# A change to a kernel

A Trainium2 kernel in Tile for eight cores. Each change is traced through the code before it is run; then its result is given, and at the end why.

## The inputs

From the reference program:

~~~python
kernel_name = 'mk_prb_d1_jaxref_r4_48e697'
_drawn_inputs = setup_float32
def setup_float32(seed: int=0):
    np.random.seed(seed)
    _w = jnp.asarray
    def _L0_attn_setup():
        import jax, jax.numpy as jnp
        import numpy as np
        B, N, D = (4, 1024, 256)
        H, F = (16, 128)
        HD = D // H
        key = jax.random.key(0)
        k1, k2, k3, k4, k5 = jax.random.split(key, 5)
        x = jax.random.normal(k1, (B, N, D), dtype=jnp.float32)
        W_qkv = jax.random.normal(k2, (3 * D, D), dtype=jnp.float32) * np.sqrt(2.0 / D)
        proj = jax.random.normal(k3, (H, HD, F), dtype=jnp.float32) / np.sqrt(HD)
        W_out = jax.random.normal(k4, (D, D), dtype=jnp.float32) * np.sqrt(2.0 / D)
        b_out = jnp.zeros((D,), dtype=jnp.float32)
        return {'x': x, 'W_qkv': W_qkv, 'proj': proj, 'W_out': W_out, 'b_out': b_out}
    _L0_attn_in = _L0_attn_setup()
    def _L0_ffn_setup():
        import jax, jax.numpy as jnp
        import numpy as np
        from jax import lax
        D = 256
        H = 1024
        E = 8
        TOPK = 2
        key = jax.random.key(0)
        ks = jax.random.split(key, 7)
        s = 0.02
        return {'x': jax.random.normal(ks[0], (2, 512, D), dtype=jnp.float32), 'W1': jax.random.normal(ks[1], (E, D, H), dtype=jnp.float32) * s, 'b1': jnp.zeros((E, H), dtype=jnp.float32), 'W2': jax.random.normal(ks[2], (E, H, D), dtype=jnp.float32) * s, 'b2': jnp.zeros((E, D), dtype=jnp.float32), 'Wr': jax.random.normal(ks[3], (D, E), dtype=jnp.float32) * s, 'br': jnp.zeros((E,), dtype=jnp.float32)}
    _L0_ffn_in = _L0_ffn_setup()
    _d = {'L0_attn_x': _L0_attn_in['x'], 'L0_attn_W_qkv': _L0_attn_in['W_qkv'], 'L0_attn_proj': _L0_attn_in['proj'], 'L0_attn_W_out': _L0_attn_in['W_out'], 'L0_attn_b_out': _L0_attn_in['b_out'], 'L0_ffn_W1': _L0_ffn_in['W1'], 'L0_ffn_b1': _L0_ffn_in['b1'], 'L0_ffn_W2': _L0_ffn_in['W2'], 'L0_ffn_b2': _L0_ffn_in['b2'], 'L0_ffn_Wr': _L0_ffn_in['Wr'], 'L0_ffn_br': _L0_ffn_in['br']}
    _x0 = _d['L0_attn_x']
    _d['L0_attn_x'] = jax.random.normal(jax.random.fold_in(jax.random.key(0), 1), (8, 512, 256), dtype=_x0.dtype)
    del _x0
    return _d
def setup_float32(seed=0):
    import zlib
    import numpy as np
    out = dict(_drawn_inputs(seed))
    spreads = {'L0_attn_b_out': (0.0, 0.1),
     'L0_ffn_b1': (0.0, 0.319),
     'L0_ffn_b2': (0.0, 0.1),
     'L0_ffn_br': (0.0, 0.1)}
    factors = {'L0_attn_proj': 3.951}
    for name, (base, spread) in spreads.items():
        noise = np.random.default_rng([zlib.crc32(name.encode()), seed]).standard_normal(out[name].shape)
        drawn = base * np.exp(spread * noise) if base else spread * noise
        out[name] = jnp.asarray(drawn.astype(out[name].dtype))
    for name, factor in factors.items():
        out[name] = (out[name] * factor).astype(out[name].dtype)
    return out
def setup_inputs():
    return {k: jnp.asarray(v).astype(jnp.bfloat16) for k, v in setup_float32(0).items()}
~~~

## The kernel

This version passes the check below.

~~~python
import numpy as np
import ml_dtypes
from concourse import mybir
import concourse.bass as bass
from concourse.libnrt import PhysicalAddress, get_dma_mask_from_physical, logical_to_physical_core_id
F32 = mybir.dt.float32
BF16 = mybir.dt.bfloat16
F16 = mybir.dt.float16
I32 = mybir.dt.int32
U32 = mybir.dt.uint32
ET = mybir.EngineType
AF = mybir.ActivationFunctionType
ALU = mybir.AluOpType
AX = mybir.AxisListType
ALLM = ("core_a", "core_b", "hbm")
NOSYNC = mybir.DependencyInfo(mybir.DependencyClass.NoSync, mybir.DependencyReason.SCHED_ONLY)
NB = 12
NX = 16
NS = NB * 128
ROW = 260
class InOrder:
    def __init__(self, tc, eng):
        self.tc, self.eng = tc, eng
    def __getattr__(self, name):
        call = getattr(self.eng, name)
        def run(*args, **kw):
            self.last = self.tc.keep_in_program_order(call(*args, **kw))
            return self.last
        return run
def input_shard_spec():
    return {"L0_attn_x": (ALLM, None, None)}
def kernel(tc, ins, outs):
    nc = tc.nc
    pe, dve, act, pool = (InOrder(tc, e) for e in (nc.tensor, nc.vector, nc.scalar, nc.gpsimd))
    out = outs[0]
    x_d = ins["L0_attn_x"]
    wqkv_d, proj_d = ins["L0_attn_W_qkv"], ins["L0_attn_proj"]
    wout_d, bout_d = ins["L0_attn_W_out"], ins["L0_attn_b_out"]
    w1_d, b1_d = ins["L0_ffn_W1"], ins["L0_ffn_b1"]
    w2_d, b2_d = ins["L0_ffn_W2"], ins["L0_ffn_b2"]
    wr_d, br_d = ins["L0_ffn_Wr"], ins["L0_ffn_br"]
    cb = np.zeros((128, 128 + 128 + 272), np.float32)
    cb[:, 0:128] = np.eye(128)
    cb[:, 128:256] = np.triu(np.ones((128, 128)), 1)
    bm = np.zeros((128, 4, 4, 17))
    for j in range(4):
        bm[32 * j:32 * j + 16, :, j, :] = 1.0
    cb[:, 256:528] = bm.reshape(128, 272)
    cb_d = nc.inline_tensor(cb.astype(ml_dtypes.bfloat16))
    it_d = nc.inline_tensor(np.broadcast_to(np.arange(512), (128, 512)).astype(np.float16))
    cf = np.zeros((128, 305), np.float32)
    cf[:, 0:128] = np.repeat(np.arange(16), 8)[None]
    cf[:, 128:136] = np.repeat(128 * np.arange(4), 2)[None]
    cf[:, 136:144] = 1025 + 64 * np.arange(8)
    cf[:, 144:152] = -1088 - 64 * np.arange(8)
    cf[:, 152:208] = np.tile(64.0 * np.arange(1, 8), 8)
    cf[:, 208:272] = np.tril(np.ones((8, 8)), -1).reshape(-1)
    cf[:, 272] = np.arange(128) // 8
    cf[:, 273:297] = np.stack([np.zeros(12), np.r_[np.arange(8), np.zeros(4)]], 1).reshape(-1)
    cf[:, 297:305] = np.arange(128)[:, None] % 8 == np.arange(8)[None]
    cf_d = nc.inline_tensor(cf)
    with tc.sbuf_pool(name="const", bufs=1) as cp, \
         tc.sbuf_pool(name="work", bufs=4) as wp, \
         tc.sbuf_pool(name="w1x", bufs=5) as xp, \
         tc.tile_pool(name="dram", bufs=1, space=bass.MemoryType.DRAM) as dp, \
         tc.psum_pool(name="phi", bufs=2) as pphi, \
         tc.psum_pool(name="mm", bufs=2) as pmm, \
         tc.psum_pool(name="acc", bufs=1) as pacc:
        warm = cp.tile([128, 512], BF16, name="warm")
        nc.gpsimd.memset(warm[:], 0.0)
        x_sb = cp.tile([128, 4, 256], BF16, name="x_sb")
        nc.sync.dma_start(out=x_sb[:], in_=x_d[0].rearrange("(i p) d -> p i d", p=128))
        cbs = cp.tile([128, 528], BF16, name="cbs")
        nc.scalar.dma_start(out=cbs[:], in_=cb_d[:, :])
        idn, triu, bmask = cbs[:, 0:128], cbs[:, 128:256], cbs[:, 256:528].rearrange("p (g f) -> p g f", g=4)
        wq_sb = cp.tile([128, 6, 256], BF16, name="wq_sb")
        wq_v = wqkv_d.rearrange("(r p) d -> p r d", p=128)
        nc.sync.dma_start(out=wq_sb[:], in_=wq_v)
        big = []
        def load(out, in_):
            d = nc.sync.dma_start(out=out, in_=in_)
            tc.keep_in_program_order(d)
            if len(big) > 1:
                tc.add_manual_dep(d.ins, big[-2].ins.name, mybir.DependencyInfo(mybir.DependencyClass.Sync, mybir.DependencyReason.DATA), reason="two in flight")
            big.append(d)
        wr_sb = cp.tile([128, 2, 8], BF16, name="wr_sb")
        nc.scalar.dma_start(out=wr_sb[:], in_=wr_d.rearrange("(c p) e -> p c e", p=128))
        br_sb = cp.tile([1, 8], BF16, name="br_sb")
        nc.scalar.dma_start(out=br_sb[:], in_=br_d[None, :])
        proj_sb = cp.tile([128, 4, 128], BF16, name="proj_sb")
        nc.gpsimd.memset(proj_sb[:], 0.0)
        cfs = cp.tile([128, 305], F32, name="cfs")
        nc.scalar.dma_start(out=cfs[:], in_=cf_d[:, :])
        pj = proj_d.rearrange("(g j) d f -> j d g f", j=4)
        for j in range(4):
            nc.sync.dma_start(out=proj_sb[32 * j:32 * j + 16, :, :], in_=pj[j])
        proj_bd = cp.tile([128, 4, 4, 128], BF16, name="proj_bd")
        nc.gpsimd.memset(proj_bd[:], 0.0)
        w1_sb = cp.tile([128, 8, 2, 1024], BF16, name="w1_sb")
        w2_sb = cp.tile([128, 8, 8, 256], BF16, name="w2_sb")
        for e in range(4):
            load(w1_sb[:, e], w1_d[e].rearrange("(c p) h -> p c h", p=128))
        b1_sb = cp.tile([64, 128], BF16, name="b1_sb")
        nc.sync.dma_start(out=b1_sb[:], in_=b1_d.rearrange("e (m p) -> (e m) p", p=128))
        iotat = cp.tile([128, 512], F16, name="iotat")
        nc.sync.dma_start(out=iotat[:], in_=it_d[:, :])
        wo_sb = cp.tile([128, 2, 256], BF16, name="wo_sb")
        nc.sync.dma_start(out=wo_sb[:], in_=wout_d.rearrange("(r p) d -> p r d", p=128))
        bb_sb = cp.tile([9, 256], BF16, name="bb_sb")
        nc.sync.dma_start(out=bb_sb[0:8, :], in_=b2_d[:, :])
        nc.sync.dma_start(out=bb_sb[8:9, :], in_=bout_d[None, :])
        for e in range(4, 8):
            load(w1_sb[:, e], w1_d[e].rearrange("(c p) h -> p c h", p=128))
        for e in range(8):
            load(w2_sb[:, e], w2_d[e].rearrange("(m p) d -> p m d", p=128))
        xg_t = dp.tile([NS, ROW], BF16, name="xg_d")
        xg_d = xg_t[:, :]
        zero = cp.tile([128, ROW], BF16, name="zero")
        nc.gpsimd.memset(zero[:], 0.0)
        mhalf = cp.tile([128, 4, 1], F32, name="mhalf")
        nc.gpsimd.memset(mhalf[:], -0.5)
        wt = cp.tile([128, 2, 2, 16, 32], BF16, name="wt")
        nc.vector.memset(wt[:], 0.0)
        vext = cp.tile([128, 4, 16, 32], BF16, name="vext")
        nc.vector.memset(vext[:], 0.0)
        nc.vector.memset(vext[:, :, :, 16:17], 1.0)
        vneg = cp.tile([128, 4, 16, 32], BF16, name="vneg")
        nc.gpsimd.memset(vneg[:], 0.0)
        m_bd = cp.tile([128, 4, 4, 32], BF16, name="m_bd")
        nc.gpsimd.memset(m_bd[:], 0.0)
        onesq = cp.tile([128, 128], BF16, name="onesq")
        nc.gpsimd.memset(onesq[:], 1.0)
        wcat = cp.tile([128, 4, 9], BF16, name="wcat")
        nc.gpsimd.memset(wcat[:], 1.0)
        kvw = pacc.tile([128, 1024], F32, name="kvw", tag="acc")
        def keep_warm(n):
            for _ in range(n):
                pe.matmul(kvw[:, 512:1024], lhsT=warm[:, 0:128], rhs=warm[:], start=True, stop=True)
        keep_warm(7)
        qkT = cp.tile([128, 2, 4, 512], BF16, name="qkT")
        wkv = cp.tile([128, 2, 512], BF16, name="wkv")
        def wtrans(r0):
            tp = pmm.tile([128, 2, 2, 128], BF16, name="tp", tag="mm")
            for r in range(2):
                for c in range(2):
                    pe.transpose(out=tp[:, c, r, :], in_=wq_sb[:, r0 + r, c * 128:(c + 1) * 128], identity=idn)
            return tp
        tk = wtrans(2)
        for c in range(2):
            act.copy(wt[:, c, 1, :, 0:16], tk[:, c].rearrange("p r (h d) -> p (r h) d", d=16))
        act.copy(wkv[:, :, 0:256], tk[:].rearrange("p c r f -> p c (r f)"))
        tq = wtrans(0)
        for c in range(2):
            act.copy(wt[:, c, 0, :, 0:16], tq[:, c].rearrange("p r (h d) -> p (r h) d", d=16))
        keep_warm(5)
        tv = wtrans(4)
        act.copy(wkv[:, :, 256:512], tv[:].rearrange("p c r f -> p c (r f)"))
        br4 = cp.tile([1, 4, 8], BF16, name="br4")
        pool.tensor_copy(br4[:], br_sb[:].rearrange("o (i e) -> o i e", i=1).to_broadcast([1, 4, 8]))
        mv = cp.tile([128, 4, 2], F32, name="mv")
        for i in range(4):
            st = wp.tile([128, 6], F32, name="st")
            nc.vector.bn_stats(out=st[:], in_=x_sb[:, i, :])
            nc.vector.bn_aggr(out=mv[:, i, :], in_=st[:])
        rstd = cp.tile([128, 4, 1], F32, name="rstd")
        nc.vector.tensor_scalar(out=rstd[:], in0=mv[:, :, 1:2], scalar1=1e-5, scalar2=None, op0=ALU.add)
        pw = nc.gpsimd.tensor_tensor(out=rstd[:], in0=rstd[:], in1=mhalf[:], op=ALU.pow)
        zf = nc.gpsimd.dma_start(out=xg_d.rearrange("(b p) r -> p b r", p=128), in_=zero[:].rearrange("p (o r) -> p o r", o=1).to_broadcast([128, NB, ROW]))
        tc.add_manual_dep(zf.ins, pw.ins.name, NOSYNC, reason="the loads come first")
        pid_i = cp.tile([128, 8], I32, name="pid_i")
        pay = cp.tile([128, 4, 2, ROW], BF16, name="pay")
        xn = [pay[:, i, 0, 0:256] for i in range(4)]
        for i in range(4):
            dve.tensor_scalar(out=xn[i], in0=x_sb[:, i, :], scalar1=mv[:, i, 0:1],
                              scalar2=rstd[:, i, :], op0=ALU.subtract, op1=ALU.mult)
        for i in range(4):
            pool.tensor_copy(pay[:, i, 1, 0:256], xn[i])
        pool.tensor_copy(pay[:, :, :, 256], cfs[:, 128:136].rearrange("p (i c) -> p i c", i=4))
        pool.iota(pid_i[:], pattern=[[0, 8]], base=0, channel_multiplier=1)
        pool.tensor_copy(pay[:, :, :, 258], pid_i[:].rearrange("p (i c) -> p i c", i=4))
        xnT = cp.tile([128, 2, 512], BF16, name="xnT")
        tp = pmm.tile([128, 2, 512], BF16, name="tp", tag="mm")
        for i in range(4):
            for c in range(2):
                pe.transpose(out=tp[:, c, i * 128:(i + 1) * 128], in_=xn[i][:, c * 128:(c + 1) * 128], identity=idn)
        dve.tensor_copy(xnT[:, 0, :], tp[:, 0, :])
        act.copy(xnT[:, 1, :], tp[:, 1, :])
        keep_warm(2)
        for j in range(4):
            pool.tensor_copy(proj_bd[32 * j:32 * j + 32, :, j, :], proj_sb[32 * j:32 * j + 32, :, :])
        def proj_mm(ps, qk, g):
            for c in range(2):
                pe.matmul(ps, lhsT=wt[:, c, qk, 4 * g:4 * g + 4, :].rearrange("p h d -> p (h d)"), rhs=xnT[:, c, :], start=(c == 0), stop=(c == 1))
        def qk_proj(qk, g, copy=act.copy):
            ps = pmm.tile([128, 512], F32, name="ps", tag="mm")
            proj_mm(ps[:], qk, g)
            copy(qkT[:, qk, g, :], ps[:])
        def nat_proj(lo, dst, ip, copy=act.copy):
            ps = pmm.tile([128, 2, 256], F32, name="ps", tag="mm")
            for ii in range(2):
                i = 2 * ip + ii
                for c in range(2):
                    pe.matmul(ps[:, ii, :], lhsT=xnT[:, c, i * 128:(i + 1) * 128], rhs=wkv[:, c, lo:lo + 256], start=(c == 0), stop=(c == 1))
            copy(dst[:, 2 * ip:2 * ip + 2, :, 0:16].rearrange("p i h d -> p (i h) d"), ps[:].rearrange("p i (h d) -> p (i h) d", d=16))
        units = []
        def phi_mm(u):
            ps = pphi.tile([128, 2, 512], F32, name="pb", tag="phi")
            if u < 8:
                g, ip = divmod(u, 2)
                for ii in range(2):
                    i = 2 * ip + ii
                    pe.matmul(ps[:, ii, :], lhsT=qkT[:, 1, g, i * 128:(i + 1) * 128], rhs=proj_bd[:, g].rearrange("p j f -> p (j f)"), start=True, stop=True)
            else:
                i, gp = divmod(u - 8, 2)
                for gg in range(2):
                    for j in range(4):
                        pe.matmul(ps[:, gg, j * 128:(j + 1) * 128], lhsT=proj_bd[:, 2 * gp + gg, j, :], rhs=qkT[:, 0, 2 * gp + gg, i * 128:(i + 1) * 128],
                                  start=True, stop=True)
            units.append((ps, wp.tile([128, 2, 512], BF16, name="e"), wp.tile([128, 2, 512], BF16, name="t")))
        def clamp(u, on_act=False):
            ps, e, t = units[u]
            if on_act:
                act.activation(t[:], ps[:], AF.Relu, scale=-1.0)
            else:
                dve.tensor_scalar(out=t[:], in0=ps[:], scalar1=0.0, scalar2=None, op0=ALU.min)
        def expo(u, neg=False):
            act.activation(units[u][1][:], units[u][2][:], AF.Exp, scale=-1.0 if neg else 1.0)
        first = set(range(4))
        def kv_mm(u, neg=False):
            g, ip = divmod(u, 2)
            _, e, t = units[u]
            for w, vv in ((t, vext if neg else vneg), (e, vext)):
                for ii in range(2):
                    for j in range(4):
                        pe.matmul(kvw[32 * j:32 * j + 32, g * 128:(g + 1) * 128], lhsT=vv[:, 2 * ip + ii, 4 * g + j, :], rhs=w[:, ii, j * 128:(j + 1) * 128],
                                  start=(j in first), stop=False, skip_group_check=True, tile_position=(0, 32 * j))
                        first.discard(j)
        ats = {}
        def at_mm(u):
            i, jp = divmod(u - 8, 2)
            _, e, t = units[u]
            if jp == 0:
                ats[i] = pmm.tile([128, 512], F32, name="at", tag="mm")
            at = ats[i][:, 0:272].rearrange("p (h d) -> p h d", d=17)
            for wi, (w, kk) in enumerate(((t, kvn), (e, kv))):
                for gg in range(2):
                    for j in range(4):
                        h = 8 * jp + 4 * gg + j
                        pe.matmul(at[:, h, :], lhsT=w[:, gg, j * 128:(j + 1) * 128], rhs=kk[:, h * 17:(h + 1) * 17],
                                  start=(jp == 0 and wi == 0 and gg == 0 and j == 0), stop=False, skip_group_check=True)
            if jp == 0:
                return
            for g in range(4):
                pe.matmul(at[:, 4 * g:4 * g + 4, :].rearrange("p h d -> p (h d)"), lhsT=qkT[:, 0, g, i * 128:(i + 1) * 128], rhs=p_bd[:, g, :], start=False, stop=True, skip_group_check=True)
        def norm(i):
            at = ats[i][:, 0:272].rearrange("p (h d) -> p h d", d=17)
            z = wp.tile([128, 16, 1], F32, name="z")
            dve.tensor_scalar(out=z[:], in0=at[:, :, 16:17], scalar1=1e-8, scalar2=None, op0=ALU.add)
            dve.reciprocal(z[:], z[:])
            an = wp.tile([128, 16, 16], BF16, name="an")
            dve.tensor_tensor(out=an[:], in0=at[:, :, 0:16], in1=z[:].to_broadcast([128, 16, 16]), op=ALU.mult)
            ats[i] = (ats[i], an)
        def fin_t(i):
            atb, an = ats[i]
            tp = atb[:, 272:400].bitcast(BF16).rearrange("p (c t) -> p c t", c=2)
            for c in range(2):
                pe.transpose(out=tp[:, c, :], in_=an[:].rearrange("p h d -> p (h d)")[:, c * 128:(c + 1) * 128], identity=idn)
            anT = wp.tile([128, 2, 128], BF16, name="anT")
            act.copy(anT[:], tp)
            ats[i] = anT
        def fin_o(i):
            for c in range(2):
                pe.matmul(acc[:, i, :], lhsT=ats[i][:, c, :], rhs=woT[:, c, :], start=False, stop=False, skip_group_check=True)
            pe.matmul(acc[:, i, :], lhsT=wT[:, i, :], rhs=bb_sb[:], start=False, stop=False, skip_group_check=True)
        lg = pmm.tile([128, 4, 8], F32, name="lg", tag="mm")
        pe.matmul(lg[:].rearrange("p i e -> p (i e)"), lhsT=onesq[0:1, :], rhs=br4[:].rearrange("o i e -> o (i e)"), start=True, stop=False, skip_group_check=True)
        for i in range(4):
            for c in range(2):
                pe.matmul(lg[:, i, :], lhsT=xnT[:, c, i * 128:(i + 1) * 128], rhs=wr_sb[:, c, :], start=False, stop=(c == 1), skip_group_check=True)
        kps = pphi.tile([128, 2, 512], F32, name="pb", tag="phi")
        for g in range(2):
            proj_mm(kps[:, g, :], 1, g)
        lgs = cp.tile([128, 4, 8], F32, name="lgs")
        dve.tensor_copy(lgs[:], lg[:])
        mx = cp.tile([128, 4, 8], F32, name="mx")
        for i in range(4):
            dve.max(out=mx[:, i, :], in_=lgs[:, i, :])
        mask = cp.tile([128, 4, 8], BF16, name="mask")
        dve.tensor_tensor(out=mask[:], in0=lgs[:], in1=mx[:, :, 1:2].to_broadcast([128, 4, 8]), op=ALU.is_ge)
        ew = cp.tile([128, 4, 8], F32, name="ew")
        dve.tensor_tensor(out=ew[:], in0=lgs[:], in1=mx[:, :, 0:1].to_broadcast([128, 4, 8]), op=ALU.subtract)
        act.copy(qkT[:, 1, 0, :], kps[:, 0, :])
        act.activation(ew[:], ew[:], AF.Exp)
        act.copy(qkT[:, 1, 1, :], kps[:, 1, :])
        pp = pmm.tile([128, 5, 8], F32, name="pp", tag="mm")
        pe.matmul(pp[:, 0:4, :].rearrange("p i e -> p (i e)"), lhsT=triu, rhs=mask[:].rearrange("p i e -> p (i e)"), start=True, stop=False, skip_group_check=True)
        for i in range(4):
            for k in range(i + 1, 5):
                pe.matmul(pp[:, k, :], lhsT=onesq[:], rhs=mask[:, i, :], start=False, stop=(i == k - 1), skip_group_check=True)
        keep_warm(2)
        phi_mm(0)
        phi_mm(1)
        clamp(0, True)
        clamp(1, True)
        pos = cp.tile([128, 5, 8], F32, name="pos")
        dve.tensor_copy(pos[:], pp[:])
        cnt = pos[:, 4, :]
        dve.tensor_tensor(out=ew[:], in0=ew[:], in1=mask[:], op=ALU.mult)
        ov = cp.tile([128, 8, 7], F32, name="ov")
        dve.tensor_tensor(out=ov[:], in0=cnt.rearrange("p (e o) -> p e o", o=1).to_broadcast([128, 8, 7]), in1=cfs[:, 152:208].rearrange("p (e k) -> p e k", k=7), op=ALU.is_gt)
        pb = cp.tile([128, 4, 8], F32, name="posb")
        dve.tensor_tensor(out=pb[:], in0=pos[:, 0:4, :], in1=cfs[:, 136:144].rearrange("p (o e) -> p o e", o=1).to_broadcast([128, 4, 8]), op=ALU.add)
        pm = cp.tile([128, 4, 8], F32, name="pm")
        dve.scalar_tensor_tensor(out=pm[:], in0=pos[:, 0:4, :], scalar=64.0, in1=mask[:], op0=ALU.is_ge, op1=ALU.mult)
        exi = cp.tile([128, 1, 8], F32, name="exi")
        dve.reduce_sum(out=exi[:, 0, :], in_=ov[:], axis=AX.X)
        sm = cp.tile([128, 4, 1], F32, name="sm")
        dve.reduce_sum(out=sm[:], in_=ew[:], axis=AX.X)
        dve.tensor_tensor(out=pb[:], in0=pb[:], in1=mask[:], op=ALU.mult)
        ovm = cp.tile([128, 8, 8], F32, name="ovm")
        dve.tensor_tensor(out=ovm[:], in0=exi[:].to_broadcast([128, 8, 8]), in1=cfs[:, 208:272].rearrange("p (e f) -> p e f", e=8), op=ALU.mult)
        dve.reciprocal(sm[:], sm[:])
        ex = cp.tile([128, 8, 1], F32, name="ex")
        dve.reduce_sum(out=ex[:], in_=ovm[:], axis=AX.X)
        dl = cp.tile([128, 1, 8], F32, name="dl")
        dve.scalar_tensor_tensor(out=dl[:, 0, :], in0=ex[:, :, 0], scalar=64.0, in1=cfs[:, 144:152], op0=ALU.mult, op1=ALU.add)
        wgt = cp.tile([128, 4, 8], F32, name="wgt")
        dve.tensor_tensor(out=wgt[:], in0=ew[:], in1=sm[:].to_broadcast([128, 4, 8]), op=ALU.mult)
        sk = cp.tile([128, 4, 8], F32, name="sk")
        dve.tensor_tensor(out=sk[:], in0=pm[:], in1=dl[:].to_broadcast([128, 4, 8]), op=ALU.mult)
        dve.tensor_tensor(out=exi[:, 0, :], in0=exi[:, 0, :], in1=ex[:, :, 0], op=ALU.add)
        dve.tensor_tensor(out=sk[:], in0=sk[:], in1=pb[:], op=ALU.add)
        dve.tensor_copy(wcat[:, :, 0:8], wgt[:])
        sl = cp.tile([128, 4, 8], F32, name="sl")
        for i in range(4):
            dve.max(out=sl[:, i, :], in_=sk[:, i, :])
        w2c = cp.tile([128, 4, 2], F32, name="w2c")
        wcs = [cp.tile([128, 4, 8], F32, name="wc%d" % c) for c in range(2)]
        for c in range(2):
            dve.tensor_tensor(out=wcs[c][:], in0=sk[:], in1=sl[:, :, c:c + 1].to_broadcast([128, 4, 8]), op=ALU.is_equal)
        idx = cp.tile([128, 4, 2], U32, name="idx")
        dve.tensor_scalar(out=idx[:], in0=sl[:, :, 0:2], scalar1=-1.0, scalar2=None, op0=ALU.add)
        for c in range(2):
            dve.tensor_tensor(out=wcs[c][:], in0=wcs[c][:], in1=wgt[:], op=ALU.mult)
        for c in range(2):
            dve.reduce_sum(out=w2c[:, :, c:c + 1], in_=wcs[c][:], axis=AX.X)
        bl = cp.tile([128, NX, 8], F32, name="bl")
        dve.tensor_tensor(out=bl[:], in0=exi[:].to_broadcast([128, NX, 8]),
                          in1=cfs[:, 0:128].rearrange("p (k e) -> p k e", e=8), op=ALU.is_le)
        dve.tensor_copy(pay[:, :, :, 257], w2c[:])
        dve.tensor_tensor(out=pay[:, :, :, 259], in0=w2c[:], in1=pay[:, :, :, 257], op=ALU.subtract)
        scat = []
        for i in range(4):
            for c in range(2):
                sc = pool.indirect_dma_start(out=xg_d, out_offset=bass.IndirectOffsetOnAxis(ap=idx[:, i, c:c + 1], axis=0),
                                             in_=pay[:, i, c, :], in_offset=None, bounds_check=NS - 1, oob_is_err=False)
                for o in scat:
                    tc.declare_no_dep(sc.ins, o.ins, reason="the scatters write different rows")
                scat.append(sc)
        ei = cp.tile([128, NX, 1], F32, name="ei")
        dve.reduce_sum(out=ei[:], in_=bl[:], axis=AX.X)
        eint = cp.tile([1, NX], I32, name="eint")
        dve.tensor_scalar(out=eint[:], in0=ei[0:1, :, 0], scalar1=7.0, scalar2=None, op0=ALU.min)
        xg = cp.tile([128, NB, ROW], BF16, name="xg")
        for lo, row, p0, p1 in ((0, 0, 0, 64), (0, 1024, 64, 128), (4, 256, 0, 64), (4, 1280, 64, 128), (8, 512, 0, 128)):
            ld = pool.dma_start(out=xg[p0:p1, lo:lo + 4, :], in_=xg_d[row:row + 4 * (p1 - p0), :].rearrange("(b p) r -> p b r", p=p1 - p0))
            for sc in scat:
                tc.add_manual_dep(ld.ins, sc.ins.name, mybir.DependencyInfo(mybir.DependencyClass.Sync, mybir.DependencyReason.DATA), reason="scattered rows")
        eall = cp.tile([128, 12, 2], F32, name="eall")
        pool.tensor_copy(eall[:].rearrange("p b s -> p (b s)"), cfs[:, 273:297])
        pool.tensor_copy(eall[:, 0:8, 0], ei[:, 0:8, 0])
        pool.tensor_copy(eall[:, 8:12, :].rearrange("p b s -> p (b s)"), ei[:, 8:16, 0])
        rb1 = cp.tile([64, 24, 1], F32, name="rb1")
        pool.tensor_scalar(out=rb1[:, :, 0], in0=eall[0:64].rearrange("p b s -> p (b s)"), scalar1=cfs[0:64, 272:273], scalar2=None, op0=ALU.is_equal)
        rb = cp.tile([64, 24, 8], BF16, name="rb")
        pool.tensor_tensor(out=rb[:], in0=rb1[:].to_broadcast([64, 24, 8]), in1=cfs[0:64, 297:305].rearrange("p (o m) -> p o m", o=1).to_broadcast([64, 24, 8]), op=ALU.mult)
        tokw = cp.tile([128, NB, 2], F32, name="tokw")
        xgT = cp.tile([128, NB, 2, 128], BF16, name="xgT")
        def gather(lo, hi):
            gt = pphi.tile([128, 2, 4, 2, 128], BF16, name="pb", tag="phi")
            for b in range(lo, hi):
                for c in range(2):
                    pe.transpose(out=gt[:, (b - lo) // 4, (b - lo) % 4, c, :], in_=xg[:, b, c * 128:(c + 1) * 128], identity=idn)
            for k, copy in ((0, dve.tensor_copy), (1, act.copy)):
                n = min(4, hi - lo - 4 * k)
                copy(xgT[:, lo + 4 * k:lo + 4 * k + n], gt[:, k, 0:n])
            pool.tensor_tensor(out=tokw[:, lo:hi, :], in0=xg[:, lo:hi, 256:258], in1=xg[:, lo:hi, 258:260], op=ALU.add)
        qk_proj(1, 2)
        expo(0, True)
        phi_mm(2)
        clamp(2)
        nat_proj(256, vext, 0)
        phi_mm(3)
        clamp(3)
        nat_proj(256, vext, 1)
        expo(1, True)
        expo(2)
        qk_proj(1, 3)
        expo(3)
        dve.tensor_scalar(out=vneg[:, :, :, 0:17].rearrange("p i h d -> p (i h) d"), in0=vext[:, :, :, 0:17].rearrange("p i h d -> p (i h) d"), scalar1=-1.0, scalar2=None, op0=ALU.mult)
        keep_warm(2)
        kv_mm(0, True)
        phi_mm(4)
        clamp(4)
        qk_proj(0, 0)
        expo(4)
        kv_mm(1, True)
        phi_mm(5)
        clamp(5)
        qk_proj(0, 1)
        expo(5)
        kv_mm(2)
        phi_mm(6)
        clamp(6)
        qk_proj(0, 2)
        expo(6)
        kv_mm(3)
        phi_mm(7)
        clamp(7)
        qk_proj(0, 3)
        expo(7)
        kv_mm(4)
        G = cp.tile([128, 2, 272], BF16, name="G")
        for c in range(2):
            gps = pmm.tile([128, 16, 17], F32, name="gps", tag="mm")
            for i in range(4):
                pe.matmul(gps[:], lhsT=xn[i][:, c * 128:(c + 1) * 128], rhs=vext[:, i, :, 0:17], start=(i == 0), stop=(i == 3))
            dve.tensor_copy(G[:, c, :], gps[:].rearrange("p h d -> p (h d)"))
        phi_mm(8)
        clamp(8)
        projT = cp.tile([128, 4, 128], BF16, name="projT")
        tp = pmm.tile([128, 4, 128], BF16, name="tp", tag="mm")
        for g in range(4):
            pe.transpose(out=tp[:, g, :], in_=proj_sb[:, g, :], identity=idn)
        dve.tensor_copy(projT[:], tp[:])
        expo(8)
        kv_mm(5)
        m_ps = pmm.tile([128, 4, 68], F32, name="m_ps", tag="mm")
        for g in range(4):
            for c in range(2):
                pe.matmul(m_ps[:, g, :], lhsT=wt[:, c, 1, 4 * g:4 * g + 4, :].rearrange("p h d -> p (h d)"), rhs=G[:, c, 68 * g:68 * g + 68], start=(c == 0), stop=(c == 1))
        phi_mm(9)
        clamp(9)
        dve.tensor_tensor(out=m_bd[:, :, :, 0:17].rearrange("p g j d -> p (g j) d"), in0=m_ps[:].rearrange("p g (j d) -> p (g j) d", d=17), in1=bmask.rearrange("p g (j d) -> p (g j) d", d=17), op=ALU.mult)
        expo(9)
        kv_mm(6)
        woT = cp.tile([128, 2, 256], BF16, name="woT")
        tp = pmm.tile([128, 2, 256], BF16, name="tp", tag="mm")
        for r in range(2):
            for c in range(2):
                pe.transpose(out=tp[:, c, r * 128:(r + 1) * 128], in_=wo_sb[:, r, c * 128:(c + 1) * 128], identity=idn)
        for g in range(4):
            pe.matmul(kvw[:, g * 128:(g + 1) * 128], lhsT=m_bd[:, g].rearrange("p j d -> p (j d)"), rhs=proj_sb[:, g, :], start=False, stop=False, skip_group_check=True)
        phi_mm(10)
        clamp(10)
        dve.tensor_copy(woT[:], tp[:])
        kv_mm(7)
        twp = pmm.tile([9, 4, 128], BF16, name="twp", tag="mm")
        for i in range(4):
            pe.transpose(out=twp[:, i, :], in_=wcat[:, i, :], identity=idn)
        wT = cp.tile([9, 4, 128], BF16, name="wT")
        kvT = cp.tile([128, 512], BF16, name="kvT")
        act.copy(kvT[:], kvw[:, 0:512])
        expo(10)
        phi_mm(11)
        tp = pmm.tile([128, 16, 32], BF16, name="tp", tag="mm")
        for g in range(4):
            pe.transpose(out=tp[:, 4 * g:4 * g + 4, :].rearrange("p j d -> p (j d)"), in_=kvT[:, g * 128:(g + 1) * 128], identity=idn)
        dve.tensor_copy(wT[:], twp[:])
        kv = cp.tile([128, 272], BF16, name="kv")
        dve.tensor_copy(kv[:].rearrange("p (h d) -> p h d", d=17), tp[:, :, 0:17])
        kvn = cp.tile([128, 272], BF16, name="kvn")
        dve.tensor_scalar(out=kvn[:], in0=kv[:], scalar1=-1.0, scalar2=None, op0=ALU.mult)
        clamp(11)
        expo(11)
        p_ps = pmm.tile([128, 4, 68], F32, name="p_ps", tag="mm")
        for g in range(4):
            pe.matmul(p_ps[:, g, :], lhsT=projT[:, g, :], rhs=kv[:, g * 68:(g + 1) * 68], start=True, stop=True)
        p_bd = cp.tile([128, 4, 68], BF16, name="p_bd")
        dve.tensor_tensor(out=p_bd[:], in0=p_ps[:], in1=bmask, op=ALU.mult)
        at_mm(8)
        acc = pacc.tile([128, 4, 256], F32, name="acc_ps", tag="acc")
        for i in range(2):
            pe.matmul(acc[:, 2 * i:2 * i + 2, :].rearrange("p i d -> p (i d)"), lhsT=idn, rhs=x_sb[:, 2 * i:2 * i + 2, :].rearrange("p i d -> p (i d)"),
                      start=True, stop=False, skip_group_check=True)
        phi_mm(12)
        clamp(12)
        expo(12)
        at_mm(9)
        bps = pmm.tile([128, 192], F32, name="bps", tag="mm")
        pe.matmul(bps[:], lhsT=b1_sb[:], rhs=rb[:].rearrange("p k m -> p (k m)"), start=True, stop=True)
        bx = cp.tile([128, 12, 2, 8], F32, name="bx")
        phi_mm(13)
        clamp(13)
        norm(0)
        dve.tensor_copy(bx[:].rearrange("p b s m -> p (b s m)"), bps[:])
        expo(13)
        at_mm(10)
        fin_t(0)
        phi_mm(14)
        clamp(14)
        expo(14)
        at_mm(11)
        fin_o(0)
        phi_mm(15)
        clamp(15)
        norm(1)
        expo(15)
        at_mm(12)
        fin_t(1)
        at_mm(13)
        gather(0, 6)
        norm(2)
        at_mm(14)
        w1x, w2x = [], {}
        for k in range(NX):
            w1x.append(xp.tile([128, 2, 1024], BF16, name="w1x"))
            rg = nc.values_load(eint[0:1, k:k + 1], engines=[ET.SP], min_val=0, max_val=7)
            load(w1x[k][:], w1_d[bass.ds(rg, 1)].rearrange("o (c p) h -> p (o c) h", p=128))
            if k > 8 and k % 2:
                w2x[k] = wp.tile([128, 8, 256], BF16, name="w2x", bufs=2)
                load(w2x[k][:], w2_d[bass.ds(rg, 1)].rearrange("o (m p) d -> p (o m) d", p=128))
        def pieces(b):
            return (("x", b), ("e", b)) if b < 8 else (("x", 2 * b - 8), ("x", 2 * b - 7))
        every = cp.tile([128, 8, 1024], BF16, name="every")
        regs = {}
        def ffn1(b):
            hp = wp.tile([128, 8, 128], BF16, name="hp", tag="t")
            ps = pphi.tile([128, 8, 128], F32, name="pb", tag="phi")
            for s, (kind, k) in reversed(list(enumerate(pieces(b)))):
                w1 = w1_sb[:, k] if kind == "e" else w1x[k][:]
                for m in range(8):
                    for c in range(2):
                        pe.matmul(ps[:, m, 64 * s:64 * s + 64], lhsT=w1[:, c, m * 128:(m + 1) * 128], rhs=xgT[:, b, c, 64 * s:64 * s + 64], start=(c == 0), stop=(c == 1))
            dve.tensor_tensor(out=hp[:].rearrange("p m (s t) -> p m s t", s=2), in0=ps[:].rearrange("p m (s t) -> p m s t", s=2),
                              in1=bx[:, b].rearrange("p s (m o) -> p m s o", o=1).to_broadcast([128, 8, 2, 64]), op=ALU.add)
            with tc.issue_after(pe.last.ins):
                k = pieces(b)[0][1]
                regs[k] = nc.values_load(eint[0:1, k:k + 1], engines=[ET.PE], min_val=0, max_val=7)
            return hp
        def gelu(hp):
            hT = wp.tile([128, 8, 128], BF16, name="hT", tag="e")
            act.activation(hT[:], hp[:], AF.Gelu)
            return hT
        def ffn2(b, hT):
            S = wp.tile([128, 512], F16, name="S")
            pool.tensor_scalar(out=S[:], in0=iotat[:], scalar1=tokw[:, b, 0:1], scalar2=tokw[:, b, 1:2], op0=ALU.is_equal, op1=ALU.mult)
            py = pmm.tile([128, 256], F32, name="py", tag="mm")
            for m in range(8):
                for s, (kind, k) in enumerate(pieces(b)):
                    if kind == "e":
                        rw = w2_sb[:, k, m, :]
                    elif s == 0:
                        rw = w2_sb[:, bass.ds(regs[k], 1), m, :].rearrange("p o f -> p (o f)")
                    else:
                        rw = w2x[k][:, m, :]
                    pe.matmul(py[64 * s:64 * s + 64, :], lhsT=hT[:, m, 64 * s:64 * s + 64], rhs=rw, start=(m == 0), stop=(m == 7), tile_position=(0, 64 * s))
            y = wp.tile([128, 256], BF16, name="y")
            act.copy(y[:], py[:])
            return S, y
        def comb(S, y, last):
            for i in range(4):
                pe.matmul(acc[:, i, :], lhsT=S[:, i * 128:(i + 1) * 128], rhs=y[:], start=False, stop=last, skip_group_check=True)
        hs, sy = {}, {}
        for b in range(NB + 3):
            if b < NB:
                hs[b] = ffn1(b)
            if b == 0:
                at_mm(15)
                fin_t(2)
                gather(6, 12)
                norm(3)
            elif b == 1:
                fin_t(3)
                fin_o(1)
                fin_o(2)
            elif b == 2:
                fin_o(3)
            if b < NB:
                hs[b] = gelu(hs[b])
            if b < 8:
                pool.memset(every[:, b], 0.0)
            if 0 <= b - 2 < NB:
                sy[b - 2] = ffn2(b - 2, hs.pop(b - 2))
            if b >= 3:
                comb(*sy.pop(b - 3), b - 3 == NB - 1)
        mine = cp.tile([128, 4, 256], BF16, name="mine")
        for i in range(4):
            nc.vector.tensor_copy(mine[:, i, :], acc[:, i, :])
        with tc.collective(replica_groups=[list(range(8))], shared_outs=[every[:]], sems=2) as cc:
            for arm in tc.SwitchCoreId([ET.Pool], n=256):
                rank = arm.logical % 8
                root = arm.logical - rank
                phys = [logical_to_physical_core_id(root + r, arm.node_id_4) for r in range(8)]
                dst = PhysicalAddress.from_phys(phys[0])
                masks = [get_dma_mask_from_physical(p, phys[0]) for p in phys]
                for hf in range(2):
                    sl = slice(512 * hf, 512 * hf + 512)
                    if rank:
                        cc.remote_dma(every[:, rank, sl], mine[:].rearrange("p i d -> p (i d)")[:, sl], remote_sem=cc.sems[hf],
                                      pid=dst.pnc, routing_id=arm.pa.rid, dma_engine_mask=masks[rank])
                if rank == 0:
                    cc.wait_entry_barrier(synchronizes=[])
                    for hf in range(2):
                        tot = sum(bin(m).count("1") for m in masks[1:])
                        cc.wait_inc(cc.sems[hf], tot, acquire=[every[:, 1:8, 512 * hf:512 * hf + 512]])
        for i in range(4):
            nc.sync.dma_start(out=out[0, i * 128:(i + 1) * 128, :], in_=mine[:, i, :])
        for i in range(4):
            eng = nc.sync if i % 2 else nc.scalar
            eng.dma_start(out=out[1:8, i * 128:(i + 1) * 128, :].rearrange("r p d -> p r d"), in_=every[:, 1:8, i * 256:(i + 1) * 256])
~~~

## The check

Each version is built for the chip and then run in the instruction-level simulator with its race detector on. The run must end, and the outputs must be finite and agree with the reference within bounds. A version can fail by a data race, a semaphore race, a deadlock, NaN or inf, wrong values, a read of memory that it has not written, or a refusal by the build. The simulator fills memory that was never written with NaN and refuses most reads of bytes that still belong to an earlier tile. Tile gives a tile its slot at its first write; tiles of one tag take their slots in the order in which the code first writes them, while other ready work may be reordered; a deadlock over slots is found when the kernel is built. The race detector takes semaphore waits and drains, with what follows from them, as order. Queue order serves between TensorE's matmuls and transposes, except in the row-tile case below; on another engine it does not order a compute instruction's write after an earlier compute instruction's read, whatever the distance. It also counts as data races, when nothing orders them, two engines on one PSUM bank and 32-partition quadrant, reads included; two matmuls from different row tiles of one tiling mode into one bank and quadrant; and two Pool instructions in which different Q7 cores both read or both write the same 16 partitions, the cores being counted from each operand's start partition. A wait on an engine's compute instruction covers its earlier compute instructions. Most reads of SBUF or PSUM bytes last written under another tensor's name are refused, padding included.

## Change 1, to the kernel above

~~~diff
--- before.py
+++ after.py
@@ -209,7 +209,10 @@
                 g, ip = divmod(u, 2)
                 for ii in range(2):
                     i = 2 * ip + ii
-                    pe.matmul(ps[:, ii, :], lhsT=qkT[:, 1, g, i * 128:(i + 1) * 128], rhs=proj_bd[:, g].rearrange("p j f -> p (j f)"), start=True, stop=True)
+                    for j in (0, 2, 1, 3):
+                        k = 2 * ii + j % 2
+                        pe.matmul(ps[:, j // 2, k * 128:(k + 1) * 128], lhsT=qkT[32 * j:32 * j + 32, 1, g, i * 128:(i + 1) * 128], rhs=proj_sb[32 * j:32 * j + 32, g, :],
+                                  start=True, stop=True, tile_position=(32 * j, 0))
             else:
                 i, gp = divmod(u - 8, 2)
                 for gg in range(2):
@@ -232,7 +235,7 @@
             for w, vv in ((t, vext if neg else vneg), (e, vext)):
                 for ii in range(2):
                     for j in range(4):
-                        pe.matmul(kvw[32 * j:32 * j + 32, g * 128:(g + 1) * 128], lhsT=vv[:, 2 * ip + ii, 4 * g + j, :], rhs=w[:, ii, j * 128:(j + 1) * 128],
+                        pe.matmul(kvw[32 * j:32 * j + 32, g * 128:(g + 1) * 128], lhsT=vv[:, 2 * ip + ii, 4 * g + j, :], rhs=w[:, j // 2, (2 * ii + j % 2) * 128:(2 * ii + j % 2 + 1) * 128],
                                   start=(j in first), stop=False, skip_group_check=True, tile_position=(0, 32 * j))
                         first.discard(j)
         ats = {}
@@ -362,10 +365,6 @@
         eint = cp.tile([1, NX], I32, name="eint")
         dve.tensor_scalar(out=eint[:], in0=ei[0:1, :, 0], scalar1=7.0, scalar2=None, op0=ALU.min)
         xg = cp.tile([128, NB, ROW], BF16, name="xg")
-        for lo, row, p0, p1 in ((0, 0, 0, 64), (0, 1024, 64, 128), (4, 256, 0, 64), (4, 1280, 64, 128), (8, 512, 0, 128)):
-            ld = pool.dma_start(out=xg[p0:p1, lo:lo + 4, :], in_=xg_d[row:row + 4 * (p1 - p0), :].rearrange("(b p) r -> p b r", p=p1 - p0))
-            for sc in scat:
-                tc.add_manual_dep(ld.ins, sc.ins.name, mybir.DependencyInfo(mybir.DependencyClass.Sync, mybir.DependencyReason.DATA), reason="scattered rows")
         eall = cp.tile([128, 12, 2], F32, name="eall")
         pool.tensor_copy(eall[:].rearrange("p b s -> p (b s)"), cfs[:, 273:297])
         pool.tensor_copy(eall[:, 0:8, 0], ei[:, 0:8, 0])
@@ -374,6 +373,10 @@
         pool.tensor_scalar(out=rb1[:, :, 0], in0=eall[0:64].rearrange("p b s -> p (b s)"), scalar1=cfs[0:64, 272:273], scalar2=None, op0=ALU.is_equal)
         rb = cp.tile([64, 24, 8], BF16, name="rb")
         pool.tensor_tensor(out=rb[:], in0=rb1[:].to_broadcast([64, 24, 8]), in1=cfs[0:64, 297:305].rearrange("p (o m) -> p o m", o=1).to_broadcast([64, 24, 8]), op=ALU.mult)
+        for lo, row, p0, p1 in ((0, 0, 0, 64), (0, 1024, 64, 128), (4, 256, 0, 64), (4, 1280, 64, 128), (8, 512, 0, 128)):
+            ld = pool.dma_start(out=xg[p0:p1, lo:lo + 4, :], in_=xg_d[row:row + 4 * (p1 - p0), :].rearrange("(b p) r -> p b r", p=p1 - p0))
+            for sc in scat:
+                tc.add_manual_dep(ld.ins, sc.ins.name, mybir.DependencyInfo(mybir.DependencyClass.Sync, mybir.DependencyReason.DATA), reason="scattered rows")
         tokw = cp.tile([128, NB, 2], F32, name="tokw")
         xgT = cp.tile([128, NB, 2, 128], BF16, name="xgT")
         def gather(lo, hi):
@@ -412,88 +415,88 @@
         kv_mm(2)
         phi_mm(6)
         clamp(6)
-        qk_proj(0, 2)
-        expo(6)
-        kv_mm(3)
-        phi_mm(7)
-        clamp(7)
-        qk_proj(0, 3)
-        expo(7)
-        kv_mm(4)
         G = cp.tile([128, 2, 272], BF16, name="G")
         for c in range(2):
             gps = pmm.tile([128, 16, 17], F32, name="gps", tag="mm")
             for i in range(4):
                 pe.matmul(gps[:], lhsT=xn[i][:, c * 128:(c + 1) * 128], rhs=vext[:, i, :, 0:17], start=(i == 0), stop=(i == 3))
-            dve.tensor_copy(G[:, c, :], gps[:].rearrange("p h d -> p (h d)"))
+            (act.copy if c else dve.tensor_copy)(G[:, c, :], gps[:].rearrange("p h d -> p (h d)"))
+        expo(6)
+        kv_mm(3)
+        phi_mm(7)
+        clamp(7)
+        qk_proj(0, 2)
+        expo(7)
+        kv_mm(4)
+        m_ps = pmm.tile([128, 4, 68], F32, name="m_ps", tag="mm")
+        for g in range(4):
+            for c in range(2):
+                pe.matmul(m_ps[:, g, :], lhsT=wt[:, c, 1, 4 * g:4 * g + 4, :].rearrange("p h d -> p (h d)"), rhs=G[:, c, 68 * g:68 * g + 68], start=(c == 0), stop=(c == 1))
         phi_mm(8)
         clamp(8)
+        qk_proj(0, 3)
+        expo(8)
+        kv_mm(5)
+        dve.tensor_tensor(out=m_bd[:, :, :, 0:17].rearrange("p g j d -> p (g j) d"), in0=m_ps[:].rearrange("p g (j d) -> p (g j) d", d=17), in1=bmask.rearrange("p g (j d) -> p (g j) d", d=17), op=ALU.mult)
         projT = cp.tile([128, 4, 128], BF16, name="projT")
         tp = pmm.tile([128, 4, 128], BF16, name="tp", tag="mm")
         for g in range(4):
             pe.transpose(out=tp[:, g, :], in_=proj_sb[:, g, :], identity=idn)
-        dve.tensor_copy(projT[:], tp[:])
-        expo(8)
-        kv_mm(5)
-        m_ps = pmm.tile([128, 4, 68], F32, name="m_ps", tag="mm")
-        for g in range(4):
-            for c in range(2):
-                pe.matmul(m_ps[:, g, :], lhsT=wt[:, c, 1, 4 * g:4 * g + 4, :].rearrange("p h d -> p (h d)"), rhs=G[:, c, 68 * g:68 * g + 68], start=(c == 0), stop=(c == 1))
         phi_mm(9)
         clamp(9)
-        dve.tensor_tensor(out=m_bd[:, :, :, 0:17].rearrange("p g j d -> p (g j) d"), in0=m_ps[:].rearrange("p g (j d) -> p (g j) d", d=17), in1=bmask.rearrange("p g (j d) -> p (g j) d", d=17), op=ALU.mult)
+        dve.tensor_copy(projT[:], tp[:])
         expo(9)
+        for g in range(4):
+            pe.matmul(kvw[:, g * 128:(g + 1) * 128], lhsT=m_bd[:, g].rearrange("p j d -> p (j d)"), rhs=proj_sb[:, g, :], start=False, stop=False, skip_group_check=True)
         kv_mm(6)
         woT = cp.tile([128, 2, 256], BF16, name="woT")
         tp = pmm.tile([128, 2, 256], BF16, name="tp", tag="mm")
         for r in range(2):
             for c in range(2):
                 pe.transpose(out=tp[:, c, r * 128:(r + 1) * 128], in_=wo_sb[:, r, c * 128:(c + 1) * 128], identity=idn)
-        for g in range(4):
-            pe.matmul(kvw[:, g * 128:(g + 1) * 128], lhsT=m_bd[:, g].rearrange("p j d -> p (j d)"), rhs=proj_sb[:, g, :], start=False, stop=False, skip_group_check=True)
+        bps = pmm.tile([128, 192], F32, name="bps", tag="mm")
+        pe.matmul(bps[:], lhsT=b1_sb[:], rhs=rb[:].rearrange("p k m -> p (k m)"), start=True, stop=True)
+        bx = cp.tile([128, 12, 2, 8], F32, name="bx")
         phi_mm(10)
         clamp(10)
-        dve.tensor_copy(woT[:], tp[:])
         kv_mm(7)
-        twp = pmm.tile([9, 4, 128], BF16, name="twp", tag="mm")
-        for i in range(4):
-            pe.transpose(out=twp[:, i, :], in_=wcat[:, i, :], identity=idn)
-        wT = cp.tile([9, 4, 128], BF16, name="wT")
         kvT = cp.tile([128, 512], BF16, name="kvT")
         act.copy(kvT[:], kvw[:, 0:512])
         expo(10)
+        dve.tensor_copy(woT[:], tp[:])
+        dve.tensor_copy(bx[:].rearrange("p b s m -> p (b s m)"), bps[:])
         phi_mm(11)
+        clamp(11)
         tp = pmm.tile([128, 16, 32], BF16, name="tp", tag="mm")
         for g in range(4):
             pe.transpose(out=tp[:, 4 * g:4 * g + 4, :].rearrange("p j d -> p (j d)"), in_=kvT[:, g * 128:(g + 1) * 128], identity=idn)
-        dve.tensor_copy(wT[:], twp[:])
         kv = cp.tile([128, 272], BF16, name="kv")
         dve.tensor_copy(kv[:].rearrange("p (h d) -> p h d", d=17), tp[:, :, 0:17])
         kvn = cp.tile([128, 272], BF16, name="kvn")
         dve.tensor_scalar(out=kvn[:], in0=kv[:], scalar1=-1.0, scalar2=None, op0=ALU.mult)
-        clamp(11)
         expo(11)
+        twp = pmm.tile([9, 4, 128], BF16, name="twp", tag="mm")
+        for i in range(4):
+            pe.transpose(out=twp[:, i, :], in_=wcat[:, i, :], identity=idn)
+        wT = cp.tile([9, 4, 128], BF16, name="wT")
+        act.copy(wT[:], twp[:])
         p_ps = pmm.tile([128, 4, 68], F32, name="p_ps", tag="mm")
         for g in range(4):
             pe.matmul(p_ps[:, g, :], lhsT=projT[:, g, :], rhs=kv[:, g * 68:(g + 1) * 68], start=True, stop=True)
         p_bd = cp.tile([128, 4, 68], BF16, name="p_bd")
-        dve.tensor_tensor(out=p_bd[:], in0=p_ps[:], in1=bmask, op=ALU.mult)
         at_mm(8)
         acc = pacc.tile([128, 4, 256], F32, name="acc_ps", tag="acc")
         for i in range(2):
             pe.matmul(acc[:, 2 * i:2 * i + 2, :].rearrange("p i d -> p (i d)"), lhsT=idn, rhs=x_sb[:, 2 * i:2 * i + 2, :].rearrange("p i d -> p (i d)"),
                       start=True, stop=False, skip_group_check=True)
         phi_mm(12)
+        dve.tensor_tensor(out=p_bd[:], in0=p_ps[:], in1=bmask, op=ALU.mult)
         clamp(12)
         expo(12)
         at_mm(9)
-        bps = pmm.tile([128, 192], F32, name="bps", tag="mm")
-        pe.matmul(bps[:], lhsT=b1_sb[:], rhs=rb[:].rearrange("p k m -> p (k m)"), start=True, stop=True)
-        bx = cp.tile([128, 12, 2, 8], F32, name="bx")
         phi_mm(13)
         clamp(13)
         norm(0)
-        dve.tensor_copy(bx[:].rearrange("p b s m -> p (b s m)"), bps[:])
         expo(13)
         at_mm(10)
         fin_t(0)
~~~

### Trace

1. The hunks in order, facts only.
   - `phi_mm`, u < 8: one K=128 matmul per `ii` becomes four K=32 matmuls at `tile_position=(32 * j, 0)`, reading `qkT` and `proj_sb` and writing column blocks of `ps` (tag "phi").
   - `kv_mm`: new index into `w`.
   - The `xg` loads move on the Pool queue from before `eall` to after `rb`.
   - `G`, `m_ps`, the `m_bd` product, `projT`, the `m_bd` matmuls, `bps`/`bx`, `twp`/`wT`, `clamp(11)` and `p_bd` move. Two copies go to ScalarE. Tag "mm" gets a new first-write order.

2. Layout. For `ii` and j, the write goes to `ps[:, j // 2, k * 128:...]` with `k = 2 * ii + j % 2`. With ii=0, j=0,2,1,3 gives (bank half 0, block 0), (1, 0), (0, 1), (1, 1). With ii=1 the blocks are 2, 2, 3, 3. All 8 blocks of 128 are written, so `clamp`, which reads all of `ps`, finds nothing unwritten. `kv_mm` reads `w[:, j // 2, (2 * ii + j % 2) * 128:...]`, the same block. The values match.

3. Operands. `qkT[32j:32j+32, 1, g, ...]` is [32,128] and `proj_sb[32j:32j+32, g, :]` is [32,128]. Both start at 0/32/64/96, agreeing with the row position, and output starts at partition 0. Rows 16 to 31 of each group are zero by the memset of `proj_sb`, and the other rows come from `pj[j]`. The shapes and contents are sound.

4. Are the writes into one bank ordered? `ps` is [128, 2, 512] F32, 4096 bytes per partition, so each `j // 2` half is one 2 KiB bank. For u=0, ii=0 the PE stream is: row tile 0 to the first bank, row tile 64 to the second, row tile 32 to the first, row tile 96 to the second. All four outputs cover partitions 0 to 127, hence all four quadrants. Row tiles 0 and 32 thus write the same bank and the same quadrants, at different columns. The Trainium skill's PSUM page states that different row tiles cannot access the same bank at the same time and that software must synchronise them; disjoint columns of the bank do not help.

5. Does anything order the pair? Between j=0 and j=1 stands only the j=2 matmul, another row tile writing another bank. `InOrder` keeps program order, with no wait added. The TensorE page gives packed tiles starts about 4 ns apart, while a 128-column stream takes about 53 ns warm, so a single matmul in between does not separate them. Its in-order completion does not help either: both are writing in the meantime. The check excludes row tiles from queue order. The waits present are for `qkT`'s copy and `proj_sb`; each concerns an earlier instruction on another engine and none makes the j=1 matmul wait on j=0. Then ii=1 starts with row tile 0 on the first bank right after row tile 32 wrote it, the same conflict again. u=7 repeats the pattern. Suspicion followed to a failure.

6. Could the build stop earlier, on slots? Tag "mm", two slots, new order: gps0, gps1, ps(0,2), m_ps, ps(0,3), projT's tp, woT's tp, bps, kvT's tp, twp, p_ps, at. projT's tp needs m_ps read, and the `m_bd` product is issued before it. bps needs `projT` copied, after `clamp(9)`. kvT's tp needs `woT` copied, before `phi_mm(11)`. twp needs the `bx` copy, also before. p_ps needs the `kv` copy; `at_mm(8)` needs `act.copy(wT...)`; ats[1] at `at_mm(10)` needs the `p_bd` product, issued after `phi_mm(12)`. Each releasing read precedes its taker, so no cycle.

7. Tag "phi" and "t"/"e": `phi_mm(11)` follows `clamp(9)`; `phi_mm(12)` follows `clamp(10)`; `clamp(11)` takes unit 7's "t", whose reader `kv_mm(7)` precedes. These close.

8. Moved reads: `bps` reads `rb`, issued on Pool long before, and `rb` does not depend on the moved loads. The loads keep their waits on every scatter and still precede `gather(0, 6)`. `p_bd` is written before `at_mm(9)` uses it; `wT` before `fin_o(0)`. The `m_bd` matmuls follow the product in program order. ScalarE reading PSUM for `G` and `wT` into SBUF is legal.

9. Weighing: build-time places close, and the values would match. The first phi unit puts two row tiles into one bank and all quadrants with nothing but queue order, on every schedule. The forecast is a PSUM data race at `phi_mm(0)`.

Verdict before the run: it fails with a data race (chance of passing: 6 in 100).

### Result

The version failed with a data race.

~~~text
concourse.bass_interp.WorkerRaceCondition: Worker process crashed during simulation: 1 (exit code 1), 2 (exit code 1), 3 (exit code 1), 4 (exit code 1), 5 (exit code 1), 6 (exit code 1), 7 (exit code 1), 8 (exit code 1)
Worker 1 raised bass_rust.PsumBankConflict: PSUM bank conflict (core 0): PE WRITE(pb_313) and the earlier PE WRITE(pb_313) both use PSUM bank 2, partitions 0-31, and nothing orders them: the earlier instruction is PE instruction #122 and engine PE is only synchronized with PE instructions through #94. PSUM collision: two Tensor Engine matmuls from different row tiles (stationary operands at SBUF partitions 0 and 32, tiling mode 32x128) write the same PSUM bank quadrant (partitions 0-127 and 0-127) without ordering. The PE array runs different row tiles of one tiling mode concurrently; on trn2  [cut]
Prior Instruction I-314 :  PE Matmult wait:S[DMAHW6_88]>=16 out=[dt.float32@pb_313_set:[[1024, 128], [1, 128]]] in=[dt.bfloat16@proj_sb_129_set:[[512, 32], [1, 128]], dt.bfloat16@qkT_192_set+2048:[[4096, 32], [1, 128]]] start_tensor_calc=True stop_tensor_calc=True tile_size=(32, 128) tile_position=(0, 0) ldweights=False  layer=timed_kernel
Current Instruction I-316 :  PE Matmult wait:S[DMAHW7_88]>=16 out=[dt.float32@pb_313_set+128:[[1024, 128], [1, 128]]] in=[dt.bfloat16@proj_sb_129_set+16384:[[512, 32], [1, 128]], dt.bfloat16@qkT_192_set+133120:[[4096, 32], [1, 128]]] start_tensor_calc=True stop_tensor_calc=True tile_size=(32, 128) tile_position=(32, 0) ldweights=False  layer=timed_kernel
Prior Instruction Traceback:
File "kernel.py", line 304, in kernel
phi_mm(0)
File "kernel.py", line 214, in phi_mm
pe.matmul(ps[:, j // 2, k * 128:(k + 1) * 128], lhsT=qkT[32 * j:32 * j + 32, 1, g, i * 128:(i + 1) * 128], rhs=proj_sb[32 * j:32 * j + 32, g, :],
File "kernel.py", line 27,
~~~

## Trying a fix

Steps 4 and 5 found this: `pb_313` is `ps` of `phi_mm(0)`, and prior I-314 and current I-316 are j=0 and j=1 at row tiles 0 and 32, both in bank 2. A repair must give each bank one row tile; two 64-row tiles do that in the same layout.

~~~diff
--- before.py
+++ after.py
@@ -210,8 +210,7 @@
                 for ii in range(2):
                     i = 2 * ip + ii
-                    for j in (0, 2, 1, 3):
-                        k = 2 * ii + j % 2
-                        pe.matmul(ps[:, j // 2, k * 128:(k + 1) * 128], lhsT=qkT[32 * j:32 * j + 32, 1, g, i * 128:(i + 1) * 128], rhs=proj_sb[32 * j:32 * j + 32, g, :],
-                                  start=True, stop=True, tile_position=(32 * j, 0))
+                    for k in range(2):
+                        pe.matmul(ps[:, k, ii * 256:(ii + 1) * 256], lhsT=qkT[64 * k:64 * k + 64, 1, g, i * 128:(i + 1) * 128], rhs=proj_bd[64 * k:64 * k + 64, g, 2 * k:2 * k + 2, :].rearrange("p j f -> p (j f)"),
+                                  start=True, stop=True, tile_position=(64 * k, 0))
             else:
                 i, gp = divmod(u - 8, 2)
~~~

Row tile 0 writes only the first bank of `ps` and row tile 64 only the second, so row tiles never share a bank. Heads 2k and 2k+1 fill columns 256*ii onward, exactly where `kv_mm` reads them, and the off-diagonal blocks of `proj_bd` are zero. The new risk is the 64-row tile mode, which no printed line uses; a fault hidden in the moved lines is the other. The slot order traced in steps 6 and 7 is untouched, so a pass is likely. Chance of passing: 85 in 100.

The patched version passed the check.

The run confirms that two 64-row tiles, one per bank, pass, and with them `kv_mm`'s new index and the moved lines; the patched version was not run on a chip. The patch cures the fault. In `phi_mm` it gives up the four 32-row tiles and reading `proj_sb`. "A repair must give each bank one row tile" is false: a wait between the pair would also do. "Which no printed line uses" is doubtful: `bps` contracts 64 rows of `b1_sb`.

## Why change 1 failed

The deciding rule comes from the message and from the Trainium skill's PSUM page: two matmuls from different row tiles of one tiling mode must not write one bank and quadrant unless something orders them. Before the change, each of these matmuls used all 128 rows, so there was one row tile.

The hazard is real on a chip: the same page reports error 1004 for such pairs at four or more fp32 columns, and these write 128.

The trace in hindsight. Steps 4 and 5 decided it, and the shared bank and the missing order that they found both hold.

One detail in step 5 is false: for `ii=1` it puts row tile 0 on the first bank "right after row tile 32 wrote it". The issue order is j=0, 2, 1, 3, then j=0, so j=3 on the second bank lies between.

The first result settles that one intervening matmul on another bank gives no order, and that the build completes, as steps 6 and 7 held. The patched version keeps the block layout of step 2, and its pass bears out the indices that `kv_mm` reads.

To carry over. When a full-height matmul is split into row tiles, list for each PSUM bank and quadrant which row tiles write it. Disjoint columns, or one matmul to another bank in between, do not order two of them.
